# A change to a kernel

A Trainium2 kernel in Tile. Each change is traced through the code before it is run; then its result is given, and at the end why.

## The inputs

From the reference program:

~~~python
kernel_name = 'mk_conv_seq_d1_conv_nchw512_10f044'
def setup_inputs(seed: int = 0):
    np.random.seed(seed)
    _w = jnp.asarray
    def _rec_inputs():
        import jax
        import jax.numpy as jnp
        _gk = jax.random.key(seed)
        x = 7.22e-05 + 1 * jax.random.normal(jax.random.fold_in(_gk, 1), (16, 512, 32, 32), jnp.float32)
        return x
    x = _rec_inputs()
    def _L0_conv_setup():
        import jax, jax.numpy as jnp
        import numpy as np
        NUM_HEADS = 4
        NUM_GROUPS = 8
        EPS = 1e-05
        key = jax.random.key(seed)
        ks = jax.random.split(key, 4)
        b, c, h, w = (16, 512, 32, 32)
        x = jax.random.normal(ks[0], (b, c, h, w), dtype=jnp.float32)
        norm_gamma = jnp.ones((c,), dtype=jnp.float32)
        norm_beta = jnp.zeros((c,), dtype=jnp.float32)
        qkv_w = jax.random.normal(ks[1], (3 * c, c), dtype=jnp.float32) * c ** (-0.5)
        qkv_b = jnp.zeros((3 * c,), dtype=jnp.float32)
        proj_w = jax.random.normal(ks[2], (c, c), dtype=jnp.float32) * c ** (-0.5)
        proj_b = jnp.zeros((c,), dtype=jnp.float32)
        return {'x': x, 'norm_gamma': norm_gamma, 'norm_beta': norm_beta, 'qkv_w': qkv_w, 'qkv_b': qkv_b, 'proj_w': proj_w, 'proj_b': proj_b}
    _L0_conv_all = _L0_conv_setup()
    _L0_conv_in = {k: v for k, v in _L0_conv_all.items() if k in ('norm_gamma', 'norm_beta', 'qkv_w', 'qkv_b', 'proj_w', 'proj_b', )}
    del _L0_conv_all
    return {
        "x": x,
        "L0_conv_norm_gamma": _L0_conv_in["norm_gamma"],
        "L0_conv_norm_beta": _L0_conv_in["norm_beta"],
        "L0_conv_qkv_w": _L0_conv_in["qkv_w"],
        "L0_conv_qkv_b": _L0_conv_in["qkv_b"],
        "L0_conv_proj_w": _L0_conv_in["proj_w"],
        "L0_conv_proj_b": _L0_conv_in["proj_b"],
    }
~~~

## The kernel

This version passes the check below. Parts that the changes do not touch are left out, as marked.

~~~python
import heapq
import math
from contextlib import ExitStack, nullcontext
import concourse.bass as bass
import concourse.tile as tile
from concourse import mybir
from concourse.bass import ds, ts
from concourse.masks import make_identity
from concourse._compat import with_exitstack
F32 = mybir.dt.float32
F32R = mybir.dt.float32r
I32 = mybir.dt.int32
AF = mybir.ActivationFunctionType
ALU = mybir.AluOpType
AX = mybir.AxisListType
P = 128
HEADS = 4
GROUPS = 8
EPS = 1e-5
BLK = 32
HALF = 512
C12 = 4096.0
DOWN = 1.0 - 2.0**-13
UP = 1.0 + 1.0 / C12
SEED = -C12 / (C12 + 1.0)
LIMIT = 1e20
def plain(t):
    return t.bitcast(F32)
class Norm:
    def __init__(self, nc, gn, ps, avg, neghalf, gamma, beta, ncc, n, tags=("acc", "acc")):
        self.tags = tags
        self.nc, self.gn, self.ps, self.avg, self.neghalf = nc, gn, ps, avg, neghalf
        self.gamma, self.beta, self.ncc, self.n = gamma, beta, ncc, n
        self.pin = lambda ins: ins
    def chunk(self, mv, x, c):
        for step in self.chunk_steps(mv, x, c):
            step()
    def chunk_steps(self, mv, x, c):
        nc = self.nc
        st = self.gn.tile([P, self.n // HALF, 6], F32, tag="st", name="st")
        def half(h):
            return nc.vector.bn_stats(st[:, h, :], x[:, ts(h, HALF)])
        def whole():
            return nc.vector.bn_aggr(mv[:, c, :], st.rearrange("p h s -> p (h s)"))
        return [lambda h=h: half(h) for h in range(self.n // HALF)] + [whole]
    def group(self, mv, first=0):
        for step in self.group_steps(mv, first):
            step()
        return self.result
    def group_steps(self, mv, first=0, sign=1.0):
        nc, gn, k = self.nc, self.gn, mv.shape[1]
        t = {}
        def tile_(n):
            t[n] = gn.tile([P, k], F32, tag=n, name=n)
            return t[n]
        def bank(n):
            tag = self.tags[n == "pv"]
            t[n] = self.ps.tile([P, HALF], F32, tag=tag, name=n)[:, :k]
            return t[n]
        def scale():
            ins = nc.vector.tensor_mul(tile_("sc"), t["rstd"], self.gamma[:, first : first + k])
            self.result = t["mu"], t["sc"]
            return ins
        return [
            lambda: nc.tensor.matmul(bank("pm"), self.avg, mv[:, :, 0], start=True, stop=True),
            lambda: nc.vector.tensor_sub(tile_("d"), mv[:, :, 0], t["pm"]),
            lambda: nc.vector.tensor_mul(tile_("d2"), t["d"], t["d"]),
            lambda: nc.vector.tensor_add(tile_("vv"), t["d2"], mv[:, :, 1]),
            lambda: nc.vector.tensor_scalar_mul(tile_("mu"), t["pm"], sign),
            lambda: nc.tensor.matmul(bank("pv"), self.avg, t["vv"], start=True, stop=True),
            lambda: nc.vector.tensor_scalar_add(tile_("ve"), t["pv"], EPS),
            lambda: nc.gpsimd.tensor_tensor(
                tile_("rstd"), t["ve"], self.neghalf[:, :k], ALU.pow
            ),
            scale,
        ]
    def shift(self, mu, sc, first=0):
        nc, k = self.nc, mu.shape[1]
        t = self.gn.tile([P, k], F32, tag="t", name="t")
        self.pin(nc.vector.tensor_mul(t, mu, sc))
        sh = self.gn.tile([P, k], F32, tag="sh", name="sh")
        self.pin(nc.vector.tensor_sub(sh, self.beta[:, first : first + k], t))
        return sh
    def apply(self, xn, x, sc, sh, c, on_scalar):
        i = slice(c, c + 1)
        if on_scalar:
            return self.nc.scalar.activation(
                xn, x, AF.Identity, bias=sh[:, i], scale=sc[:, i]
            )
        return self.nc.vector.tensor_scalar(xn, x, sc[:, i], sh[:, i], ALU.mult, ALU.add)
@with_exitstack
def attention_block(
    ctx: ExitStack,
    tc: tile.TileContext,
    x: bass.AP,
    gamma: bass.AP,
    beta: bass.AP,
    qkv_wT: bass.AP,
    qk_b: bass.AP,
    v_b: bass.AP,
    proj_wT: bass.AP,
    proj_b: bass.AP,
    out: bass.AP,
):
    nc = tc.nc
    B, C, N = x.shape
    NCC = C // P
    NH2 = N // HALF
    NB = N // P
    GC = C // GROUPS
    SCALE = 1.0 / math.sqrt(C // HEADS)
    assert C // HEADS == P and P % GC == 0 and GC % 32 == 0 and NCC == 4 and NH2 == 2
    dims = (B, C, N, NCC, NH2, NB, GC, SCALE)
    const = ctx.enter_context(tc.tile_pool(name="const", bufs=1))
    avg = const.tile([P, P], F32, name="avg")
    neghalf = const.tile([P, NCC], F32, name="neghalf")
    gamma_sb = const.tile([P, NCC], F32, name="gamma_sb")
    beta_sb = const.tile([P, NCC], F32, name="beta_sb")
    qkb_sb = const.tile([P, 2 * NCC], F32, name="qkb_sb")
    vb_sb = const.tile([P, NCC], F32, name="vb_sb")
    projb_sb = const.tile([P, NCC], F32, name="projb_sb")
    flag = const.tile([1, 1], I32, name="flag")
    consts = (avg, neghalf, gamma_sb, beta_sb, qkb_sb, vb_sb, projb_sb)
    sources = (gamma, beta, qkv_wT, qk_b, v_b, proj_wT, proj_b)
    with ExitStack() as fast:
        fast_path(fast, tc, x, sources, out, consts, flag, dims)
    redo = nc.values_load(flag[0:1, 0:1], min_val=0, max_val=1,
                          skip_runtime_bounds_check_because="a comparison's result: 0 or 1")
    with tc.If(redo > 0, label="redo"):
        with ExitStack() as general:
            general_path(general, tc, x, sources, out, consts, dims)
class Job:
    def __init__(self, name, needs, first, second, finish, passes, whole=False):
        self.name, self.needs, self.whole = name, needs, whole
        self.first, self.second, self.finish = first, second, finish
        self.behind, self.hold, self.lets_go, self.over, self.held = None, False, False, False, None
        self.cost = 0.857 * passes if whole else 3 * 0.227 * passes
AHEAD = 2
BANKS = 8
LAG = 4
SPLIT = (1,)
NEGATIVE = (0, 2, 3)
UNITS = tuple((2 * j + half + 2, ("w", j, half)) for j in range(8) for half in range(2)), (
    (4, ("w", 0, 0)), (5, ("w", 0, 1)), (6, ("w", 2, 0)), (7, ("w", 2, 1)),
    (8, ("w", 3, 0)), (9, ("w", 3, 1)), (9, ("d", 1, 0)), (9, ("s", 1, 0)),
    (10, ("d", 1, 1)), (10, ("s", 1, 1)),
    (11, ("w", 4, 0)), (12, ("w", 4, 1)), (13, ("h", 1, 0)), (13, ("h", 1, 1)),
    (14, ("w", 5, 0)), (15, ("w", 5, 1)), (16, ("w", 6, 0)), (17, ("w", 6, 1)),
    (18, ("w", 7, 0)), (19, ("w", 7, 1)),
)
ENDS = [{kind_j for _, kind_j in units[:2]} for units in UNITS], [
    {kind_j for _, kind_j in units[-2:]} for units in UNITS]
SUM_COST = 0.857 - len(SPLIT) / 8 * (0.857 - 3 * 0.227)
ORDERS = ((1, 4, 6, 2, 5, 7, 3), (1, 6, 7, 5, 4, 3, 2))
TOGETHER = ((1,), (6,), (7, 5), (4, 3), (2,))
CHAIN = (1, 6, 5, 3)
BEFORE = {p: (-1.0 / UP) ** i for i, p in enumerate(CHAIN)}
AFTER = {p: (-UP) ** i for i, p in enumerate(CHAIN)}
ADDS_TO = {1: ("c11",), 2: ("c11",), 6: ("c21",), 7: ("c21", "c22"), 4: ("c21",), 5: ("c22",),
           3: ("c12",)}
FACTOR_A = {1: "a11", 2: "a12", 3: "s4", 4: "a22", 5: "s1", 6: "s2", 7: "s3"}
FACTOR_B = {1: "b11", 2: "b21", 3: "b22", 4: "t4", 5: "t1", 6: "t2", 7: "t3"}
SUMS_A = (("s1", "+", "a21", "a22"), ("s2", "-", "s1", "a11"), ("s3", "-", "a11", "a21"),
          ("s4", "-", "a12", "s2"))
SUMS_B = {"t1": ("b12", "b11"), "t2": ("b22", "t1"), "t3": ("b22", "b12"), "t4": ("t2", "b21")}
def fast_path(ctx, tc, x, sources, out, consts, flag, dims):
    nc = tc.nc
    B, C, N, NCC, NH2, NB, GC, SCALE = dims
    gamma, beta, qkv_wT, qk_b, v_b, proj_wT, proj_b = sources
    avg, neghalf, gamma_sb, beta_sb, qkb_sb, vb_sb, projb_sb = consts
    DRAM, PSUM = bass.MemoryType.DRAM, bass.MemoryType.PSUM
    KAPPA = SCALE * UP**3
    KC = NCC // 2
    one = ctx.enter_context(tc.tile_pool(name="one", bufs=1))
    big = ctx.enter_context(tc.tile_pool(name="big", bufs=37))
    lpool = ctx.enter_context(tc.tile_pool(name="l", bufs=1))
    vpool = ctx.enter_context(tc.tile_pool(name="v", bufs=NB - len(SPLIT)))
    wpool = ctx.enter_context(tc.tile_pool(name="w", bufs=6))
    ypool = ctx.enter_context(tc.tile_pool(name="y", bufs=5))
    gn = ctx.enter_context(tc.tile_pool(name="gn", bufs=2))
    dpool = ctx.enter_context(tc.tile_pool(name="rows", bufs=4, space=DRAM))
    kept = ctx.enter_context(tc.tile_pool(name="kept", bufs=1, space=DRAM))
    ps = ctx.enter_context(tc.tile_pool(name="ps", bufs=1, space=PSUM))
    banks_in_turn = list(range(BANKS))
    def new_bank(name, hold=False):
        k = banks_in_turn.pop(0)
        if not hold:
            banks_in_turn.append(k)
        return ps.tile([P, HALF], F32, tag=f"acc{k}", name=name), k
    def let_go(k):
        banks_in_turn.append(k)
    latest = {}
    def pin(ins):
        latest[ins.ins.engine] = tc.keep_in_program_order(ins)
        return ins
    act, dve, pool, sp, pe = nc.scalar, nc.vector, nc.gpsimd, nc.sync, nc.tensor
    def whole_tile(name, dtype=F32):
        return big.tile([P, N], dtype, tag="big", name=name)
    def upper(h, a, on_scalar=False):
        if on_scalar:
            pin(act.mul(h, a, DOWN))
        else:
            pin(dve.tensor_scalar_mul(h, a, DOWN))
    done = set()
    def parts(key, a, side, on_scalar=False):
        t = [whole_tile(f"{'_'.join(map(str, key))}_{i}", F32R) for i in range(3)]
        return t, part_steps(t, a, side, on_scalar, key)
    def part_steps(t, a, side, on_scalar, key):
        h, s, r = t
        hf, sf = plain(h), plain(s)
        def last():
            pin(dve.scalar_tensor_tensor(r, sf, -C12, hf, ALU.mult, ALU.add))
            done.add(key)
        if side == "x":
            return [
                lambda: upper(h, a(), on_scalar),
                lambda: pin(dve.tensor_sub(s, a(), hf)),
                last,
            ]
        return [
            lambda: upper(h, a(), on_scalar),
            lambda: pin(dve.scalar_tensor_tensor(s, hf, UP, a(), ALU.mult, ALU.subtract)),
            last,
        ]
    kept_w, full_w, wt, raw_w = {}, {}, {}, {}
    for key in ([("qk", p, g) for p in ORDERS[0] for g in range(2)]
                + [(k, i) for k in ("v", "proj") for i in range(NCC)]):
        n = "kept_" + "_".join(map(str, key))
        kept_w[key] = kept.tile([P, 3 * HALF], F32, tag=n, name=n)
    def new_w(b, key):
        t = wpool.tile([P, 3 * HALF], F32R, tag="w", name=f"w_{b}_{'_'.join(map(str, key))}")
        wt[b, key] = [t[:, ts(i, HALF)] for i in range(3)]
        return plain(t)
    def load_w(b, key):
        pin(sp.dma_start(new_w(b, key), kept_w[key]))
        done.add(("w", b, key))
    def load_raw(key, t, eng=None):
        site, m = key
        raw_w[key] = t
        if site == "v":
            pin((eng or sp).dma_start(t, qkv_wT[ts(m, P), 2 * C : 3 * C]))
        else:
            pin((eng or sp).dma_start(
                t.rearrange("p (c n) -> p c n", c=NCC),
                proj_wT.rearrange("(c p) n -> p c n", p=P)[:, :, ts(m, P)],
            ))
        done.add(("raw", key))
    def load_factors(g, eng=None):
        src = qkv_wT.rearrange("(c p) n -> p c n", p=P)
        t = [whole_tile(f"blocks_{g}_{i}") for i in range(4)]
        for i, name in enumerate(("a11", "a12", "a21", "a22", "s1", "s2", "s3", "s4")):
            raw_w[name, g] = t[i // 2][:, ts(i % 2, HALF)]
            if i < 4:
                for w in range(2):
                    m = w * HEADS + 2 * g + i // 2
                    pin((eng or sp).dma_start(
                        raw_w[name, g][:, ts(w, KC * P)].rearrange("p (c n) -> p c n", c=KC),
                        src[:, ds(KC * (i % 2), KC), ts(m, P)],
                    ))
    def factor_sums(g):
        def sum_(to, sign, i, j):
            f = dve.tensor_add if sign == "+" else dve.tensor_sub
            pin(f(raw_w[to, g], raw_w[i, g], raw_w[j, g]))
        def scale(p):
            t = raw_w[FACTOR_A[p], g]
            pin(act.mul(t, t, BEFORE[p]))
        return ([lambda s=s: sum_(*s) for s in SUMS_A]
                + [lambda p=p: scale(p) for p in CHAIN[1:]])
    def make_w(b, key, on_scalar=True):
        full_w[b, key] = new_w(b, key)
        source = (FACTOR_A[key[1]], key[2]) if key[0] == "qk" else key
        return part_steps(wt[b, key], lambda: raw_w[source], "w", on_scalar, ("w", b, key))
    def keep_w(b, key):
        pin(pool.dma_start(kept_w[key], full_w.pop((b, key))))
    begun, in_chain = set(), {}
    raw_b, part_b, qkr, qp, kp, vs, os_, op = {}, {}, {}, {}, {}, {}, {}, {}
    def qk_job(b, p, pair):
        g, w = divmod(pair, 2)
        key, name = ("qk", p, g), FACTOR_B[p]
        def a(k, c):
            return wt[b, key][k][:, ts(w * KC + c, P)]
        def moving(k, c):
            return part_b[b, name][k][:, ts(c, HALF)]
        def first():
            return [(a(1, c), moving(2, c)) for c in range(KC)]
        def second():
            return [(a(k, c), moving(k // 2, c)) for c in range(KC) for k in (0, 2)]
        def finish(bank):
            if (b, w, 2 * g) not in qkr:
                for h in (2 * g, 2 * g + 1):
                    qkr[b, w, h] = whole_tile(f"qk_{b}_{w}_{h}")
            scale = AFTER.get(p, -1.0 if p == 4 else 1.0)
            for name in ADDS_TO[p]:
                row, half = int(name[1]) - 1, int(name[2]) - 1
                c = qkr[b, w, 2 * g + row][:, ts(half, HALF)]
                m = w * HEADS + 2 * g + row
                if (b, pair, name) not in begun:
                    begun.add((b, pair, name))
                    if p == 7:
                        pin(dve.tensor_scalar_add(c, bank, qkb2[:, m : m + 1]))
                        continue
                    pin(act.activation(c, bank, AF.Identity, bias=qkb2[:, m : m + 1],
                                       scale=scale))
                elif abs(scale) == 1.0:
                    (pin(dve.tensor_add(c, c, bank)) if scale > 0 else
                     pin(dve.tensor_sub(c, c, bank)))
                else:
                    pin(dve.scalar_tensor_tensor(c, bank, scale, c, ALU.mult, ALU.add))
            done.add(("qk", b, p, pair))
        job = Job(("qk", b, p, pair), [("w", b, key), ("xp", b, name)], first, second, finish, KC)
        i = CHAIN.index(p) if p in CHAIN else -1
        if i >= 0:
            job.hold, job.lets_go = True, i == len(CHAIN) - 1
            job.behind = in_chain.get((b, pair))
            in_chain[b, pair] = job
        return job
    def whole_qk_job(b, w, h, half):
        m = w * HEADS + h
        def second():
            return [(raw_w[f"a{h % 2 + 1}{c // KC + 1}", h // 2][:, ts(w * KC + c % KC, P)],
                     x_of(b, c, half)) for c in range(NCC)]
        def finish(bank):
            if half == 0:
                qkr[b, w, h] = whole_tile(f"qk_{b}_{w}_{h}")
            pin(act.activation(qkr[b, w, h][:, ts(half, HALF)], bank, AF.Identity,
                               bias=qkb2[:, m : m + 1], scale=1.0 / UP))
            done.add(("qkw", b, w, h, half))
        return Job(("qkw", b, w, h, half), [("xn", b, c, half) for c in range(NCC)], None, second,
                   finish, NCC, True)
    again = {}
    def load_again(b, m, half):
        t = again[b, m, half] = ypool.tile([P, HALF], F32, tag="y", name=f"y_{b}_{m}_{half}")
        pin(pool.dma_start(t, x[b, ts(m, P), ts(half, HALF)]))
    def proj_job(b, m, half):
        i = ts(half, HALF)
        key = ("proj", m)
        def w(k, c):
            return wt[b + 1, key][k][:, ts(c, P)]
        def first():
            return [(w(1, c), op[b, c][2][:, i]) for c in range(NCC)]
        def second():
            return [(w(k, c), op[b, c][k // 2][:, i]) for c in range(NCC) for k in (0, 2)]
        def finish(bank):
            assert ("pb", m) in done
            t = again.pop((b, m, half))
            pin(dve.scalar_tensor_tensor(t, bank, pb2[:, m : m + 1], t, ALU.add, ALU.add))
            pin((sp if b == B - 1 else pool).dma_start(out[b, ts(m, P), i], t))
        return Job(("proj", b, m, half), [("w", b + 1, key)] + [("op", b, c) for c in range(NCC)],
                   first, second, finish, NCC)
    def v_job(b, j):
        whole = b == 0
        def w(k, c):
            return wt[b, ("v", c)][k]
        def block(c):
            return f"b{c // KC + 1}{j // (NB // 2) + 1}"
        i = lambda c: ds(c % KC * HALF + j % (NB // 2) * P, P)
        def first():
            return [(part_b[b, block(c)][2][:, i(c)], w(1, c)) for c in range(NCC)]
        def second():
            if whole:
                return [(raw_b[b, block(c)][:, i(c)], raw_w["v", c]) for c in range(NCC)]
            return [(part_b[b, block(c)][k // 2][:, i(c)], w(k, c))
                    for c in range(NCC) for k in (0, 2)]
        def finish(bank):
            if whole:
                vs[b, j] = (vpool.tile([P, C], F32, tag="vp00" if j in SPLIT else "v",
                                       bufs=1 if j in SPLIT else None, name=f"v_{b}_{j}"))
                pin(act.copy(vs[b, j], bank))
            elif j in SPLIT:
                vp[b, j] = [vpool.tile([P, C], F32R, tag=f"vp{SPLIT.index(j)}{i}", bufs=1,
                                       name=f"vp_{b}_{j}_{i}") for i in range(3)]
                vs[b, j] = whole_tile(f"v_{b}_{j}")[:, :C]
                pin(act.mul(vs[b, j], bank, UP))
                z = start["v", b, NB - 1] - 4
                spread(z, z + 6, part_steps(vp[b, j], lambda: vs[b, j], "w", True, ("vp", b, j)))
            else:
                vs[b, j] = vpool.tile([P, C], F32, tag="v", name=f"v_{b}_{j}")
                pin(act.mul(vs[b, j], bank, -UP if j in NEGATIVE else 1.0))
        half = j // (NB // 2)
        needs = [("xn", b, c, half) for c in range(NCC)] if whole else [
            k for c in range(NCC) for k in (("w", b, ("v", c)), ("xp", b, block(c)))]
        return Job(("v", b, j), needs, first, second, finish, NCC, whole)
    pt, tot, po, bank_of, ep, vp = {}, {}, {}, {}, {}, {}
    def score_job(b, h, j, half):
        i = ts(half, HALF)
        def finish(bank):
            if half == 0:
                pt[b, h, j] = whole_tile(f"p_{b}_{h}_{j}")
            pin(act.activation(pt[b, h, j][:, i], bank, AF.Exp, scale=KAPPA))
        def first():
            return [(kp[b, h][1][:, ts(j, P)], qp[b, h][2][:, i])]
        def second():
            return [(kp[b, h][k][:, ts(j, P)], qp[b, h][k // 2][:, i]) for k in (0, 2)]
        return Job(("att", b, h, j, half), [("qp", b, h), ("kp", b, h)], first, second, finish, 1)
    def split_exponentials(b, h, j):
        ep[b, h, j], steps = parts(("ep", b, h, j), lambda: pt[b, h, j], "x", True)
        return steps
    def sum_up(b, h, kind, j, half):
        i = ts(half, HALF)
        unit = b, h, kind, j, half
        first, last = (unit[2:] in ends[b > 0] for ends in ENDS)
        if first:
            po[half], bank_of[half] = new_bank(f"po_{b}_{h}_{half}", True)
        def add(w, m, stop=False):
            pin(pe.matmul(po[half], w, m, start=first, stop=stop, skip_group_check=True))
        if kind == "w":
            add(vs[b, j][:, ts(h, P)], pt[b, h, j][:, i], last)
        elif kind == "s":
            pin(act.mul(po[half], po[half], SEED))
        else:
            assert {("ep", b, h, j), ("vp", b, j)} <= done, unit
            for k in (1,) if kind == "d" else (0, 2):
                add(vp[b, j][k][:, ts(h, P)], ep[b, h, j][2 if k == 1 else k // 2][:, i])
        if last:
            if half == 0:
                os_[b, h] = whole_tile(f"o_{b}_{h}")
            pin(act.copy(os_[b, h][:, i], po[half]))
            let_go(bank_of[half])
            done.add(("o", b, h, half))
    def running_sum(b, h, j):
        if j == 0:
            return
        t = pt[b, h, j]
        if j == 1:
            tot[b, h] = whole_tile(f"tot_{b}_{h}")
            pin(dve.tensor_add(tot[b, h], pt[b, h, 0], t))
        else:
            pin(dve.tensor_add(tot[b, h], tot[b, h], t))
        if j == NB - 1 and (b, h) != (B - 1, HEADS - 1):
            denominators(b, h)
    spans = one.tile([BLK, B * HEADS], F32, name="spans")
    rinv = {}
    def sums_over_keys(b, h):
        turned = whole_tile(f"tt_{b}_{h}")
        pin(dve.transpose(turned, tot.pop((b, h))))
        part = lpool.tile([P, N // BLK], F32, tag="part", name=f"part_{b}_{h}")
        pin(dve.tensor_reduce(part, turned.rearrange("p (c m) -> p c m", m=BLK), AX.X, ALU.add))
        l = lpool.tile([BLK, 4, BLK], F32, tag="l", name=f"l_{b}_{h}")
        pin(dve.tensor_add(l[:, 0, :], part[ts(0, BLK), :], part[ts(1, BLK), :]))
        pin(dve.tensor_add(l[:, 1, :], part[ts(2, BLK), :], part[ts(3, BLK), :]))
        pin(dve.tensor_add(l[:, 2, :], l[:, 0, :], l[:, 1, :]))
        return l
    def span(b, h, l, r):
        worst = lpool.tile([BLK, BLK], F32, tag="worst", name=f"worst_{b}_{h}")
        i = b * HEADS + h
        pin(dve.scalar_tensor_tensor(
            worst, l, 1.0, r, ALU.mult, ALU.max, accum_out=spans[:, i : i + 1]
        ))
    def denominators(b, h):
        l = sums_over_keys(b, h)
        pin(dve.transpose(l[:, 3, :], l[:, 2, :]))
        r = lpool.tile([BLK, BLK], F32, tag="r", bufs=2, name=f"r_{b}_{h}")
        pin(dve.reciprocal(r, l[:, 3, :]))
        row = dpool.tile([1, N], F32, tag="row", name=f"row_{b}_{h}")
        pin(pool.dma_start(row.rearrange("o (c i) -> (o c) i", i=BLK), r))
        span(b, h, l[:, 3, :], r)
        rinv[b, h] = whole_tile(f"rinv_{b}_{h}")
        pin(pool.dma_start(rinv[b, h], row.to_broadcast((P, N))))
    def divide(b, h):
        o = os_[b, h]
        assert {("o", b, h, 0), ("o", b, h, 1)} <= done
        pin(dve.scalar_tensor_tensor(o, o, UP**2 if b else UP, rinv.pop((b, h)), ALU.mult, ALU.mult))
        done.add(("o", b, h))
    norm = {}
    def x_of(b, c, half):
        return raw_b[b, f"b{c // KC + 1}{half + 1}"][:, ts(c % KC, HALF)]
    def load_x(b, c, half, eng=None):
        name = f"b{c // KC + 1}{half + 1}"
        if (b, name) not in raw_b:
            raw_b[b, name] = whole_tile(f"x_{b}_{name}")
        pin((eng or pool).dma_start(x_of(b, c, half), x[b, ts(c, P), ts(half, HALF)]))
    def chunk_steps(b, c):
        if c == 0:
            norm[b] = gn.tile([P, NCC, 2], F32, tag="mv", name=f"mv_{b}")
        mv = norm[b]
        st = gn.tile([P, NH2, 6], F32, tag="st", name=f"st_{b}_{c}")
        def half(i):
            pin(dve.bn_stats(st[:, i, :], x_of(b, c, i)))
        def both():
            pin(dve.bn_aggr(mv[:, c, :], st.rearrange("p h s -> p (h s)")))
        return [lambda i=i: half(i) for i in range(NH2)] + [both]
    def group_steps(b, k=None):
# ... lines 483 to 485 left out
        def small(name):
            t[name] = gn.tile([P, n], F32, tag=f"{name}{n}", name=f"{name}_{b}_{k.start}")
            return t[name]
        def bank(name, columns):
            a = new_bank(f"{name}_{b}_{k.start}")[0][:, :n]
            t[name] = a
            pin(pe.matmul(a, avg, columns, start=True, stop=True))
        def about():
            mv = norm[b]
            pin(dve.tensor_sub(small("d"), mv[:, k, 0], t["pm"]))
            pin(dve.tensor_mul(small("d2"), t["d"], t["d"]))
            pin(dve.tensor_add(small("vv"), t["d2"], mv[:, k, 1]))
            pin(dve.tensor_copy(small("mu"), t["pm"]))
        def root():
            pin(dve.tensor_scalar_add(small("ve"), t["pv"], EPS))
            pin(pool.tensor_tensor(small("rstd"), t["ve"], neghalf[:, :n], ALU.pow))
        def scale():
            pin(dve.tensor_mul(small("sc"), t["rstd"], gamma_sb[:, k]))
            pin(dve.tensor_mul(small("t"), t["mu"], t["sc"]))
            pin(dve.tensor_sub(small("sh"), beta_sb[:, k], t["t"]))
            for c in range(n):
                norm[b, k.start + c] = t["sc"][:, c : c + 1], t["sh"][:, c : c + 1]
# ... lines 508 to 510 left out
    def normalise(b, c, half, on_scalar=False):
        sc, sh = norm[b, c]
        t = x_of(b, c, half)
        if on_scalar:
            pin(act.activation(t, t, AF.Identity, bias=sh, scale=sc))
        else:
            pin(dve.tensor_scalar(t, t, sc, sh, ALU.mult, ALU.add))
        done.add(("xn", b, c, half))
    def x_sum(b, name):
        i, j = (raw_b[b, k] for k in SUMS_B[name])
        raw_b[b, name] = whole_tile(f"x_{b}_{name}")
        pin(dve.tensor_sub(raw_b[b, name], i, j))
    def x_parts(b, name, on_scalar=False):
        if name[0] == "b":
            row, half = int(name[1]) - 1, int(name[2]) - 1
            assert all(("xn", b, KC * row + c, half) in done for c in range(KC))
        part_b[b, name], steps = parts(("xp", b, name), lambda: raw_b[b, name], "x", on_scalar)
        return steps
    def qk_parts(b, h, on_scalar=False):
        if b == 0 and h < 2:
            assert all(("qkw", b, w, h, i) in done for w in range(2) for i in range(NH2)), (b, h)
        else:
            pairs = [h // 2 * 2 + w for w in range(2)]
            assert all(("qk", b, p, pair) in done for p in ORDERS[b > 0] for pair in pairs), (b, h)
        qp[b, h], first = parts(("qp", b, h), lambda: qkr[b, 0, h], "x", on_scalar)
        kp[b, h], second = parts(("kp", b, h), lambda: qkr[b, 1, h], "w", on_scalar)
        return [s for two in zip(first, second) for s in two]
    def o_parts(b, h, on_scalar=False):
        assert ("o", b, h) in done
        op[b, h], steps = parts(("op", b, h), lambda: os_[b, h], "x", on_scalar)
        return steps
    names = []
    for b in range(B):
        names += [("v", b, j) for j in range(NB)]
        if b == 0:
            whole = [("qkw", b, w, h, half)
                     for h in range(2) for w in range(2) for half in range(NH2)]
            split = [("qk", b, p, pair) for p in ORDERS[0] for pair in (2, 3)]
            names += whole[:4]
            for i in range(4):
                names += [whole[4 + i], split[i]]
            names += split[4:]
        else:
            names += [("qk", b, p, pair) for ps_ in TOGETHER for pair in range(NCC) for p in ps_]
        if b:
            names += [("proj", b - 1, m, half) for m in range(NCC) for half in range(NH2)]
        names += [("att", b, h, j, half)
                  for h in range(HEADS) for j in range(NB) for half in range(NH2)]
    make = {"v": v_job, "qkw": whole_qk_job, "qk": qk_job, "proj": proj_job, "att": score_job}
    jobs = [make[n[0]](*n[1:]) for n in names]
    begins, now = [], 0.0
    for job in jobs:
        begins.append(now)
        now += job.cost + (SUM_COST if job.name[0] == "att" else 0.0)
    begins.append(now)
    start = dict(zip(names, begins))
    needed = {n: begins[max(0, i - AHEAD)] for i, n in enumerate(names)}
    tasks, count = [], [0]
    def at(time, step):
        count[0] += 1
        heapq.heappush(tasks, (time, count[0], step))
    def spread(a, z, steps):
        for i, s in enumerate(steps):
            at(a + (z - a) * i / len(steps), s)
    def lazily(make_steps, n, *args):
        held = []
        def step(i):
            if i == 0:
                held.extend(make_steps(*args))
                assert len(held) == n, (len(held), n)
            held[i]()
        return [lambda i=i: step(i) for i in range(n)]
    def run_tasks(until):
        while tasks and tasks[0][0] <= until:
            heapq.heappop(tasks)[2]()
    def head(b, h):
        if h < HEADS:
            return start["att", b, h, 0, 0]
        return start["v", b + 1, 0] if b + 1 < B else begins[-1]
    FETCH = 9.0
# ... lines 591 to 612 left out
    at(-60, lambda: [load_raw(("v", c), ypool.tile([P, HALF], F32, tag="y", name=f"rv0_{c}"))
                     for c in range(NCC)])
    at(-50, lambda: load_factors(0))
    at(-45, lambda: load_factors(1))
    first_qk = start["qk", 0, ORDERS[0][0], 2]
    need_sum = {4: ("t1", "t2", "t4"), 7: ("t3",)}
    steps, late = [], []
    for i, p in enumerate(ORDERS[0]):
        to = steps if i < 5 else late
        to += [lambda n=n: x_sum(0, n) for n in need_sum.get(p, ())]
# ... lines 623 to 630 left out
    steps = factor_sums(0)
    for i, p in enumerate(ORDERS[0]):
        steps += lazily(make_w, 3, 0, ("qk", p, 0))
        steps.append(lambda p=p: keep_w(0, ("qk", p, 0)))
# ... lines 635 to 637 left out
    def last_loads():
        t = raw_w["last"] = whole_tile("last_w")[:, :C]
        pin(sp.dma_start(t, proj_wT[ts(HEADS - 1, P), :]))
        for m in range(NCC):
            last_x[m] = whole_tile(f"last_x_{m}")
            pin(pool.dma_start(last_x[m], x[B - 1, ts(m, P), :]))
    for b in range(B):
# ... lines 645 to 669 left out
        if b == 0:
            z = start["qk", b, ORDERS[0][0], 2]
            spread(z + 1, z + 9, lazily(qk_parts, 6, b, 0, True))
            z = start["att", b, 0, 0, 0]
            spread(z + 3, z + 14, lazily(qk_parts, 6, b, 1, True))
        else:
            z = start["qk", b, ORDERS[1][-1], 3] + 3
            spread(z, z + 8, lazily(qk_parts, 6, b, 0, True))
            spread(z + 8, z + 16, lazily(qk_parts, 6, b, 1, True))
# ... lines 679 to 690 left out
        else:
            a = start["qk", b + 1, ORDERS[1][1], 2]
            z = start["proj", b, 0, 0] - 4
            for h in range(HEADS):
# ... lines 695 to 700 left out
    pb2 = one.tile([P, NCC], F32, name="pb2")
    def projection_bias(m):
        a = new_bank(f"pb_{m}")[0][:, :1]
        for c in range(NCC):
            pin(pe.matmul(a, raw_w["proj", m][:, ts(c, P)], vb_sb[:, c : c + 1],
                          start=(c == 0), stop=(c == NCC - 1)))
        pin(dve.tensor_add(pb2[:, m : m + 1], a, projb_sb[:, m : m + 1]))
        done.add(("pb", m))
    qkb2 = one.tile([P, 2 * NCC], F32, name="qkb2")
    def qk_biases():
        pin(dve.tensor_scalar_mul(qkb2, qkb_sb, 1.0 / UP))
    at(3.0, qk_biases)
    primer = one.tile([BLK, 1], F32, name="primer")
    ones = one.tile([BLK, 1], F32, name="ones")
# ... lines 715 to 726 left out
    run_tasks(-5.0)
    first_v = jobs[: NB // 2]
    for job in first_v:
        job.bank, job.held = new_bank(f"first_{job.name[2]}", True)
    stats = [chunk_steps(0, c) for c in range(NCC)]
    groups = [group_steps(0, slice(c, c + 1)) for c in range(NCC)]
    def values(c, some):
        for job in some:
            w, m = job.second()[c]
            pin(pe.matmul(job.bank, w, m, start=(c == 0), stop=(c == NCC - 1)))
    def warm(n):
        for _ in range(n):
            pin(pe.matmul(idle, avg, avg, start=True, stop=True))
    idle, idle_bank = new_bank("idle", True)
    idle = idle[:, :P]
    warm(14)
    for s in stats[0]:
        s()
    nothing = lambda: None
    for c in range(NCC):
        more = stats[c + 1] if c + 1 < NCC else [nothing] * 3
        steps, early = groups[c], max(0, c - 2)
        if c < 2:
            fill = [lambda: warm(3 * c), lambda: warm(2 + 5 * c)]
        else:
            fill = [lambda j=j: values(c - 2, first_v[j : j + 1]) for j in range(2)]
        fill[0]()
        steps[0]()
        more[0]()
        steps[1]()
        fill[1]()
        more[1]()
        steps[2]()
        steps[3]()
        more[2]()
        steps[4]()
        for half in range(NH2):
            normalise(0, c, half, True)
        if c >= 2:
            values(c - 2, first_v[2:])
    values(NCC - 2, first_v)
    values(NCC - 1, first_v)
    run_tasks(-1.0)
    for job in first_v:
        job.finish(job.bank)
        let_go(job.held)
    let_go(idle_bank)
    def ready(job):
        missing = [k for k in job.needs if k not in done]
        assert not missing, (job.name, missing)
    def emit_first(job):
        name = "acc_" + "_".join(map(str, job.name))
        if job.behind:
            job.bank, job.held = job.behind.bank, job.behind.held
        else:
            job.bank, job.held = new_bank(name, job.hold)
        if job.whole:
            return
        ready(job)
        products = job.first()
        for i, (w, m) in enumerate(products):
            pin(pe.matmul(job.bank, w, m, start=(i == 0 and not job.behind),
                          stop=(i == len(products) - 1), skip_group_check=True))
        pin(act.mul(job.bank, job.bank, SEED))
    def emit_second(job):
        ready(job)
        products = job.second()
        for i, (w, m) in enumerate(products):
            pin(pe.matmul(job.bank, w, m, start=(job.whole and i == 0),
                          stop=(i == len(products) - 1), skip_group_check=True))
        job.finish(job.bank)
        job.over = True
        if job.lets_go:
            let_go(job.held)
    waiting, summing = [], []
    def catch_up(n):
        while waiting and waiting[0][0] <= n:
            sum_up(*waiting.pop(0)[1])
        while summing and summing[0][0] <= n:
            b, h, j = summing.pop(0)[1]
            if b and j in SPLIT:
                for step in split_exponentials(b, h, j):
                    step()
            running_sum(b, h, j)
    emitted = len(first_v)
    run_tasks(begins[emitted])
    for n, job in enumerate(jobs):
        if n < len(first_v):
            continue
        kind = job.name[0]
        ahead = 1 if kind in ("v", "proj") else AHEAD
        while (emitted < len(jobs) and emitted <= n + ahead
               and (jobs[emitted].behind is None or jobs[emitted].behind.over)):
            emit_first(jobs[emitted])
            emitted += 1
        emit_second(job)
        catch_up(n if kind == "att" else n + LAG)
        if kind == "att":
            b, h, j, half = job.name[1:]
            if (j, half) == (0, 0):
                waiting.extend((n + late, (b, h, *unit)) for late, unit in UNITS[b > 0])
            if half == 1:
                summing.append((n + 1, job.name[1:4]))
        run_tasks(begins[n + 1])
    b = B - 1
    run_tasks(begins[-1] - 1)
    last_w = raw_w["last"]
    catch_up(len(jobs) + LAG)
    h = HEADS - 1
    l = sums_over_keys(b, h)
    every = lpool.tile([P, BLK], F32, tag="part", name="every")
    pin(dve.reciprocal(every[:BLK], l[:, 2, :]))
    for q in range(1, P // BLK):
        pin(dve.tensor_copy(every[ts(q, BLK)], every[:BLK]))
    inv = whole_tile("rinv_last")
    for half in range(NH2):
        i, k = ts(half, HALF), HALF // BLK
        pin(dve.transpose(
            inv[:, i], every[:, ts(half, k)].unsqueeze(2).to_broadcast([P, k, BLK])
        ))
        o = os_[b, h][:, i]
        pin(dve.scalar_tensor_tensor(o, o, UP, inv[:, i], ALU.mult, ALU.mult))
    span(b, h, l[:, 2, :], every[:BLK])
    total = lpool.tile([BLK, BLK], F32, tag="total", name="total")
    row = lpool.tile([BLK, BLK], F32, tag="total_row", name="total_row")
    all_ = gn.tile([1, 1], F32, tag="fine", name="fine")
    pin(dve.memset(total, 0.0))
    pin(dve.tensor_reduce(total[:, :1], spans, AX.X, ALU.add))
    pin(dve.transpose(row, total))
    pin(dve.tensor_reduce(all_, row[:1], AX.X, ALU.add))
    pin(dve.tensor_scalar(flag, all_, LIMIT, 0.0, ALU.is_le, ALU.is_equal))
    outputs = [(m, half) for half in range(NH2) for m in range(NCC)]
    banks = {}
    def last_first(m, half):
        name = f"last_{m}_{half}"
        a = banks[m, half] = new_bank(name)[0]
        for c in range(h):
            pin(pe.matmul(a, wt[B, ("proj", m)][1][:, ts(c, P)],
                          op[b, c][2][:, ts(half, HALF)], start=(c == 0), stop=(c == h - 1),
                          skip_group_check=True))
        pin(act.mul(a, a, SEED))
    def last_second(m, half):
        for c in range(h):
            for k in (0, 2):
                pin(pe.matmul(banks[m, half], wt[B, ("proj", m)][k][:, ts(c, P)],
                              op[b, c][k // 2][:, ts(half, HALF)], start=False, stop=False,
                              skip_group_check=True))
    last_first(*outputs[0])
    for i, (m, half) in enumerate(outputs):
        if i + 1 < len(outputs):
            last_first(*outputs[i + 1])
        last_second(m, half)
    for i, (m, half) in enumerate(outputs):
        a, k = banks[m, half], ts(half, HALF)
        pin(pe.matmul(a, last_w[:, ts(m, P)], os_[b, h][:, k], start=False, stop=True,
                      skip_group_check=True))
        t = last_x[m][:, k]
        pin(dve.scalar_tensor_tensor(t, a, pb2[:, m : m + 1], t, ALU.add, ALU.add))
        pin((sp, act)[i % 2].dma_start(out[b, ts(m, P), k], t))
    for engine, ins in list(latest.items()):
        with tc.issue_after(ins.ins):
            tc.mark_branch_hint_location("redo", hint="LikelyTaken", engines=[engine])
def general_path(ctx, tc, x, sources, out, consts, dims):
    nc = tc.nc
    B, C, N, NCC, NH2, NB, GC, SCALE = dims
    qkv_wT, proj_wT = sources[2], sources[5]
    avg, neghalf, gamma_sb, beta_sb, qkb_sb, vb_sb, projb_sb = consts
    pool = ctx.enter_context(tc.tile_pool(name="g_one", bufs=1))
    work = ctx.enter_context(tc.tile_pool(name="g_two", bufs=2))
    rows = ctx.enter_context(tc.tile_pool(name="g_rows", bufs=NB))
    ps_s = ctx.enter_context(tc.tile_pool(name="g_ps_s", bufs=1, space=bass.MemoryType.PSUM))
    ps_t = ctx.enter_context(tc.tile_pool(name="g_ps_t", bufs=2, space=bass.MemoryType.PSUM))
    ps_a = ctx.enter_context(tc.tile_pool(name="g_ps_a", bufs=2, space=bass.MemoryType.PSUM))
    ident = pool.tile([P, P], F32, name="ident")
    make_identity(nc, ident)
    wqkv = [pool.tile([P, 3 * C], F32, name=f"gw_{c}") for c in range(NCC)]
    wproj = [pool.tile([P, C], F32, name=f"gwp_{c}") for c in range(NCC)]
    for c in range(NCC):
        nc.gpsimd.dma_start(wqkv[c], qkv_wT[ts(c, P), :])
        nc.gpsimd.dma_start(wproj[c], proj_wT[ts(c, P), :])
    norm = Norm(nc, work, ps_a, avg, neghalf, gamma_sb, beta_sb, NCC, N)
    def product(lhs, rhs):
        acc = ps_a.tile([P, HALF], F32, tag="acc", name="g_acc")
        for c in range(NCC):
            nc.tensor.matmul(acc, lhs(c), rhs(c), start=(c == 0), stop=(c == NCC - 1))
        return acc
    with tc.For_i(0, B, 1) as b:
        xs = [pool.tile([P, N], F32, name=f"gx_{c}") for c in range(NCC)]
        xn = [pool.tile([P, N], F32, name=f"gxn_{c}") for c in range(NCC)]
        vs = [pool.tile([P, C], F32, name=f"gv_{j}") for j in range(NB)]
        q = [pool.tile([P, N], F32, name=f"gq_{w}") for w in range(2)]
        o = [pool.tile([P, N], F32, name=f"go_{h}") for h in range(HEADS)]
        mv = work.tile([P, NCC, 2], F32, tag="mv", name="g_mv")
        for c in range(NCC):
            nc.gpsimd.dma_start(xs[c], x[ds(b, 1), ts(c, P), :].rearrange("b p n -> (b p) n"))
            norm.chunk(mv, xs[c], c)
        mu, sc = norm.group(mv)
        sh = norm.shift(mu, sc)
        for c in range(NCC):
            norm.apply(xn[c], xs[c], sc, sh, c, True)
        for j in range(NB):
            acc = product(lambda c: xn[c][:, ts(j, P)], lambda c: wqkv[c][:, 2 * C : 3 * C])
            nc.scalar.copy(vs[j], acc)
        for h in range(HEADS):
            for w in range(2):
                i = w * HEADS + h
                for half in range(NH2):
                    acc = product(
# ... lines 935 to 939 left out
            l = work.tile([P, NB], F32, tag="l", name="g_l")
            ps = []
            for pair in range(NB // 2):
                s = ps_s.tile([P, 2, N], F32, tag="s", name="g_s")
# ... lines 944 to 949 left out
                nmax = work.tile([P, 2], F32, tag="nmax", name="g_nmax")
                nc.vector.tensor_reduce(nmax, s, AX.X, ALU.max, negate=True)
                nc.scalar.mul(nmax, nmax, SCALE)
                for i in range(2):
                    p = rows.tile([P, N], F32, tag="p", name="g_p")
# ... lines 955 to 959 left out
            rinv = work.tile([P, NB], F32, tag="rinv", name="g_rinv")
            nc.vector.reciprocal(rinv, l)
            for qb, p in enumerate(ps):
                nc.scalar.activation(p, p, AF.Identity, scale=rinv[:, qb : qb + 1])
                pT = work.tile([P, NB, P], F32, tag="pT", name="g_pT")
                for g in range(NB // 4):
                    t = ps_t.tile([P, 4, P], F32, tag="t", name="g_t")
# ... lines 967 to 969 left out
                acc = ps_a.tile([P, HALF], F32, tag="acc", name="g_po")
                for j in range(NB):
                    nc.tensor.matmul(
                        acc[:, :P], vs[j][:, ts(h, P)], pT[:, j, :],
                        start=(j == 0), stop=(j == NB - 1),
                    )
# ... lines 976 to 978 left out
        for i in range(NCC):
            for half in range(NH2):
                acc = product(lambda c: wproj[c][:, ts(i, P)], lambda c: o[c][:, ts(half, HALF)])
                y = work.tile([P, HALF], F32, tag="y", name="g_y")
# ... lines 983 to 987 left out
def kernel(**inputs):
# ... lines 989 to 991 left out
    def a(name):
        return np.asarray(inputs[name])
    def columns(v):
        return np.ascontiguousarray(v.reshape(-1, 128).T)
# ... lines 996 to 1011 left out
    args = [
        nc.dram_tensor(f"in_{n}", v.shape, mybir.dt.from_np(v.dtype), kind="ExternalInput").ap()
        for n, v in arrays.items()
    ]
    args.append(nc.dram_tensor("out_y", (b, c, h * w), F32, kind="ExternalOutput").ap())
# ... lines 1017 to 1021 left out
~~~

## The check

Each version is built for the chip and then run in the instruction-level simulator with its race detector on. The run must end, and the outputs must be finite and agree with the reference within bounds. A version can fail by a data race, a semaphore race, a deadlock, NaN or inf, wrong values, a read of memory that it has not written, or a refusal by the build. The simulator fills memory that was never written with NaN and refuses most reads of bytes that still belong to an earlier tile. Tile gives a tile its slot at its first write; tiles of one tag take their slots in the order in which the code first writes them, while other ready work may be reordered; a deadlock over slots is found when the kernel is built. The race detector takes semaphore waits and drains, with what follows from them, as order. Queue order serves between TensorE's matmuls and transposes, except in the row-tile case below; on another engine it does not order a compute instruction's write after an earlier compute instruction's read, whatever the distance. It also counts as data races, when nothing orders them, two engines on one PSUM bank and 32-partition quadrant, reads included; two matmuls from different row tiles of one tiling mode into one bank and quadrant; and two Pool instructions in which different Q7 cores both read or both write the same 16 partitions, the cores being counted from each operand's start partition. A wait on an engine's compute instruction covers its earlier compute instructions. Most reads of SBUF or PSUM bytes last written under another tensor's name are refused, padding included.

## Change 1, to the kernel above

~~~diff
--- before.py
+++ after.py
@@ -138,21 +138,21 @@
 AHEAD = 2
 BANKS = 8
 LAG = 4
-SPLIT = (1,)
-NEGATIVE = (0, 2, 3)
+SPLIT = (1, 2)
+NEGATIVE = (0, 3)
 UNITS = tuple((2 * j + half + 2, ("w", j, half)) for j in range(8) for half in range(2)), (
-    (4, ("w", 0, 0)), (5, ("w", 0, 1)), (6, ("w", 2, 0)), (7, ("w", 2, 1)),
-    (8, ("w", 3, 0)), (9, ("w", 3, 1)), (9, ("d", 1, 0)), (9, ("s", 1, 0)),
-    (10, ("d", 1, 1)), (10, ("s", 1, 1)),
-    (11, ("w", 4, 0)), (12, ("w", 4, 1)), (13, ("h", 1, 0)), (13, ("h", 1, 1)),
-    (14, ("w", 5, 0)), (15, ("w", 5, 1)), (16, ("w", 6, 0)), (17, ("w", 6, 1)),
-    (18, ("w", 7, 0)), (19, ("w", 7, 1)),
+    (6, ("w", 0, 0)), (7, ("w", 0, 1)), (8, ("w", 3, 0)), (9, ("w", 3, 1)),
+    (10, ("d", 1, 0)), (10, ("d", 2, 0)), (10, ("s", 1, 0)),
+    (11, ("d", 1, 1)), (11, ("d", 2, 1)), (11, ("s", 1, 1)),
+    (12, ("w", 4, 0)), (13, ("w", 4, 1)), (14, ("h", 1, 0)), (14, ("h", 1, 1)),
+    (15, ("h", 2, 0)), (15, ("h", 2, 1)), (16, ("w", 5, 0)), (17, ("w", 5, 1)),
+    (18, ("w", 6, 0)), (19, ("w", 6, 1)), (20, ("w", 7, 0)), (21, ("w", 7, 1)),
 )
 ENDS = [{kind_j for _, kind_j in units[:2]} for units in UNITS], [
     {kind_j for _, kind_j in units[-2:]} for units in UNITS]
 SUM_COST = 0.857 - len(SPLIT) / 8 * (0.857 - 3 * 0.227)
-ORDERS = ((1, 4, 6, 2, 5, 7, 3), (1, 6, 7, 5, 4, 3, 2))
-TOGETHER = ((1,), (6,), (7, 5), (4, 3), (2,))
+ORDERS = ((1, 4, 6, 2, 5, 7, 3), (1, 6, 7, 5, 3, 4, 2))
+TOGETHER = ((1,), (6,), (7, 5), (3, 4), (2,))
 CHAIN = (1, 6, 5, 3)
 BEFORE = {p: (-1.0 / UP) ** i for i, p in enumerate(CHAIN)}
 AFTER = {p: (-UP) ** i for i, p in enumerate(CHAIN)}
@@ -172,7 +172,7 @@
     KAPPA = SCALE * UP**3
     KC = NCC // 2
     one = ctx.enter_context(tc.tile_pool(name="one", bufs=1))
-    big = ctx.enter_context(tc.tile_pool(name="big", bufs=37))
+    big = ctx.enter_context(tc.tile_pool(name="big", bufs=36))
     lpool = ctx.enter_context(tc.tile_pool(name="l", bufs=1))
     vpool = ctx.enter_context(tc.tile_pool(name="v", bufs=NB - len(SPLIT)))
     wpool = ctx.enter_context(tc.tile_pool(name="w", bufs=6))
@@ -363,7 +363,7 @@
                     for c in range(NCC) for k in (0, 2)]
         def finish(bank):
             if whole:
-                vs[b, j] = (vpool.tile([P, C], F32, tag="vp00" if j in SPLIT else "v",
+                vs[b, j] = (vpool.tile([P, C], F32, tag=f"vp{SPLIT.index(j)}0" if j in SPLIT else "v",
                                        bufs=1 if j in SPLIT else None, name=f"v_{b}_{j}"))
                 pin(act.copy(vs[b, j], bank))
             elif j in SPLIT:
@@ -831,7 +831,7 @@
     b = B - 1
     run_tasks(begins[-1] - 1)
     last_w = raw_w["last"]
-    catch_up(len(jobs) + LAG)
+    catch_up(len(jobs) + 2 * LAG)
     h = HEADS - 1
     l = sums_over_keys(b, h)
     every = lpool.tile([P, BLK], F32, tag="part", name="every")
~~~

### Trace

1. The hunks, in order.
- `SPLIT` (1,) to (1, 2) and `NEGATIVE` to (0, 3): j=2 leaves the "v" tag for the split form.
- `UNITS[1]`: new lateness for the PV matmuls into `po[half]`, with `d`, `h` for j=2 added.
- `ORDERS[1]`, `TOGETHER`: product 3 before 4, affecting bank hold and `big` lifetimes.
- `big` bufs 37 to 36; `vpool` bufs follow as 6.
- Whole V for batch 0: tag `vp00` or `vp10`.
- The last `catch_up` reaches `len(jobs) + 8`.

2. Space. `big` loses 1 x 4096 B per partition. Tag "v" goes from 7 to 6 slots of 2048 B. Tags `vp00..vp02` gain `vp10..vp12`, 3 x 2048 B. Net: -4096 - 2048 + 6144 = 0 B. The allocation does not grow.

3. Does the arithmetic of the split still hold? `NEGATIVE` must list the `w` units issued before `s`. The new order before `s` is w0, w3, d1, d2; `s` then runs `act.mul(po[half], po[half], SEED)`. w0 and w3 carry `-UP`, and SEED x -UP = C12/(C12+1) x (C12+1)/C12 = 1, so they come out at weight 1. w4 to w7 follow `s` with factor 1.0. d1 and d2 both take `SEED` once, then h1 and h2 add. One `s` per half serves both blocks because all terms of the low part are linear in the bank. j=2 moved out of `NEGATIVE` and gets `act.mul(vs, bank, UP)` like j=1. Values agree.

4. Start and stop flags. `ENDS` takes `units[:2]` = w0 halves and `units[-2:]` = w7 halves. So `start=first` is on w0 only, the first matmul into the bank; `stop` on w7. Each half has its own bank, so one half's `first_mm` cannot clear the other's bits, which the Trainium skill's PSUM page warns of for groups sharing a bank and quadrant. Within the bank later matmuls have start False and add. `d`, `h` units are never first or last. ScalarE's `s` write leaves the bits set, as that page states, so h1 adds to the scaled sum.

5. Are the parts made before use? For head start n0, `summing` gets (n+1) when half is 1: j=1 at n0+4, j=2 at n0+6. Units d1, d2 come at n0+10 and n0+11, after `("ep", b, h, 2)` is in `done`. For `("vp", b, 2)`: `z = start["v", b, 7] - 4`, steps at z, z+2, z+4 = the start of v7; the finish of j=2 runs several jobs before z (a v job costs 2.72, so z falls between v5 and v6). All steps run before the scores. The assertion holds. `pt` for w3 half 0 at n0+8: exponentials of j=3 were emitted at n0+6 and n0+7.

6. Lifetimes of the `vp` slots (bufs=1). Batch b reads `vp[b, 2]` last in h2 at n0+15 of head 3, the last attention job. The next `vp[b+1, 2]` is written at z of the next batch, later. For batch 0, `vs[0, 2]` sits in `vp10`, last read by w2 at n0+6 and n0+7 of head 3 under UNITS[0]; batch 1 writes `vp10` after that. `SPLIT.index(2)` = 1 gives the same tag name on both sides. Under the old text both whole tiles would have met in `vp00`; the hunk separates them.

7. The "v" slots. Blocks 0, 3, 4, 5, 6, 7 make six tiles for six slots. At the next batch's v0 (n0+16) w0, w3, w4 are already issued; w5 and w6 follow in that job's `catch_up(n0+20)`, w7 half 0 too, and w7 half 1 at n0+17. v0 needs one slot and has three; v1 and v2 go to `big`; v3 to v7 find the rest. No cycle.

8. PSUM banks. `po` half 0 is held from n0+6 to n0+20, half 1 from n0+7 to n0+21. The next head takes its first at n0+22, so at most two are held, leaving six for scores with AHEAD = 2. In the products of a later batch four chain banks are held, leaving four in rotation for three open jobs. With 3 ahead of 4, each chain lets go sooner. `emit_first` requires `behind.over`; 3 of pair 0 follows 5 of pair 0, which is three pairs back, so the loop does not stall.

9. Does product order matter to the sums? First writers: c11 from 1, c21 from 6, c22 from 7, c12 from 3. Product 4 has its own bank and only subtracts into c21. Swapping 3 and 4 leaves each sum's terms unchanged. `CHAIN` order 1, 6, 5, 3 is kept, so `in_chain` links are the same.

10. The end. The last attention job is index len-1 = n0+15, so unit 21 is due at len+5. The old limit len+4 would have left w7 half 1 out, its bank held and `os_` unfinished; len+8 takes it. All eight banks are then back for the eight `last_first` calls, and `running_sum` for j=7 (due n0+16) is taken too.

11. `divide` asserts both `o` halves. They now arrive at the next head's jobs 4 and 5 instead of 2 and 3, so the task must lie past about 5 x 1.494 = 7.5 time units after that head's start. The lines scheduling it are left out; this is not judged further.

12. `big` with 36 slots. In a later batch's head, at n0+12: `pt` 4, 5, 6 plus two `ep` triples make 9, against 6 before; at n0+14 `pt` 5, 6, 7 plus 6 are again 9 when the exponential is written. The V phase holds one more whole tile, `vs[b, 2]`, until v7's start. So pressure rises by up to three with one slot less. Could a pinned first write wait for a release behind it on the same queues? That depends on x loads and splits of the next batch, whose scheduling is in left-out lines (645 to 700). The total cannot be formed; it remains the open risk, which would be a deadlock at build.

13. Operands. The new `d` and `h` matmuls use F32R [128,128] against F32R [128,512] into one bank, the same forms as j=1. `split_exponentials` for j=2 reads `pt` written by ACT two jobs earlier; Tile places the waits.

14. Weighing. Every printed dependency closes: scale signs, tags, V slots, banks, final catch-up. The riskiest new access is `ep[b, h, 2]` read at n0+10, closed by the `summing` entry at n0+6 and its assertion. What could still fail is slot pressure in `big`, a deadlock, then the unseen `divide` timing. The coordinated adjustments of tag, tail and slots point to a pass.

Verdict before the run: it passes the check (chance of passing: 73 in 100).

### Result

The version passed the check.

## Why change 1 passed

A near version deadlocked:

~~~text
DeadlockException: Deadlock detected!
Tile last_3_1_23401 (needed by I-23402, InstMatmult from kernel.py::864) is waiting for a slot of tag 'acc7' of pool 'ps' (bufs=1); all of that tag's slots are held by last_0_0_23330.
If the tiles on a line above must be live at the same time, raise bufs= for their tag or give some of them another tag.
  line 1017, in kernel: with tile.TileContext(nc) as tc:
~~~

From that version to this one:

~~~diff
--- before.py
+++ after.py
@@ -832,5 +832,5 @@
     run_tasks(begins[-1] - 1)
     last_w = raw_w["last"]
-    catch_up(len(jobs) + LAG)
+    catch_up(len(jobs) + 2 * LAG)
     h = HEADS - 1
     l = sums_over_keys(b, h)
~~~

It holds because the tail drains every PV unit. The new `UNITS` entry `(21, ("w", 7, 1))` falls due at n0+21. The last head has 16 attention jobs, so `len(jobs)` is n0+16 and that unit is due at `len(jobs)` + 5. `catch_up(len(jobs) + 2 * LAG)` reaches `len(jobs)` + 8 and runs `let_go(bank_of[half])`.

The near version kept `+ LAG`, which stops at `len(jobs)` + 4. Unit 21 is never emitted, its bank never returns to `banks_in_turn`, and seven banks rotate. All eight `last_first` calls precede the loop that finishes and reads the banks, so the eighth, `last_3_1`, draws the bank of the first, `last_0_0`. That is the message: `last_3_1` waits for 'acc7', held by `last_0_0`, whose release lies behind it. The old table ended at 19, due at `len(jobs)` + 3, inside the old limit.

The rule comes from the code's bank rotation and the message. The near version was refused while building, so nothing reaches a chip.

The trace in hindsight. Step 10 decided it: it computed len+5 against len+4 and named the held bank and the eight `last_first` calls.

Step 12 is false in "plus two `ep` triples make 9, against 6 before": the d units at 10 and 11 are the last readers of each triple's third tile, so n0+12 holds 3 + 4 = 7, against 3 + 2 = 5. "again 9" at n0+14 is 7 likewise. A count of 9 does occur at n0+6, against an old peak of 6, so its rise of three stands.

Step 13's "two jobs earlier" holds for half 0 of `pt` only: half 1 of j=2 is written at n0+5, one job before the split at n0+6; the step's conclusion does not depend on it.

Steps 11 and 12 left `divide` timing and `big` pressure to left-out lines; the result settles that both build and run. Step 14 named an `ep` read as riskiest, and leaned on coordinated edits, a guess.

To carry over. When a change lengthens a deferred-work schedule, compare its largest delay with the limit of the final drain, and count the rotating banks left if one unit is never issued.
